# A change to a kernel

A Trainium2 kernel in raw Bass. Each change is traced through the code before it is run; then its result is given, and at the end why.

## The inputs

From the reference program:

~~~python
kernel_name = 'mk_early_fusion_d2_tok_img1024_r4_2afa81'
~~~

The reference program's inputs, by name, type and shape:

~~~text
x: float32 [8, 256, 256, 1]
txt: float32 [8, 32, 256]
L0_tok_Wa: float32 [1024, 1]
L0_tok_ba: float32 [1]
L0_tok_Wd1: float32 [3072, 3]
L0_tok_bd1: float32 [3]
L0_tok_Wd2: float32 [12288, 3]
L0_tok_bd2: float32 [3]
L0_tok_Wd3: float32 [49152, 3]
L0_tok_bd3: float32 [3]
L0_attn_Wq: float32 [256, 256]
L0_attn_bq: float32 [256]
L0_attn_Wk: float32 [256, 256]
L0_attn_bk: float32 [256]
L0_attn_Wv: float32 [256, 256]
L0_attn_bv: float32 [256]
L0_ffn_router_weight: float32 [8, 256]
L0_ffn_correction_bias: float32 [8]
L0_ffn_w_gate: float32 [8, 256, 128]
L0_ffn_w_up: float32 [8, 256, 128]
L0_ffn_w_down: float32 [8, 128, 256]
L0_ffn_sw_gate: float32 [256, 128]
L0_ffn_sw_up: float32 [256, 128]
L0_ffn_sw_down: float32 [128, 256]
L1_attn_Wq: float32 [256, 256]
L1_attn_bq: float32 [256]
L1_attn_Wk: float32 [64, 256]
L1_attn_bk: float32 [64]
L1_attn_Wv: float32 [64, 256]
L1_attn_bv: float32 [64]
L1_attn_Wo: float32 [256, 256]
L1_attn_bo: float32 [256]
L1_ffn_gate_w: float32 [8, 256]
L1_ffn_lb_bias: float32 [8]
L1_ffn_expert_gate_w: float32 [8, 128, 256]
L1_ffn_expert_up_w: float32 [8, 128, 256]
L1_ffn_expert_down_w: float32 [8, 256, 128]
L1_ffn_shared_gate_w: float32 [256, 256]
L1_ffn_shared_up_w: float32 [256, 256]
L1_ffn_shared_down_w: float32 [256, 256]
~~~

## The kernel

This version passes the check below. Parts that the changes do not touch are left out, as marked.

~~~python
from contextlib import ExitStack
import concourse.bass as bass
from concourse import mybir
ALU = mybir.AluOpType
ACT = mybir.ActivationFunctionType
AX_X = mybir.AxisListType.X
F32 = mybir.dt.float32
F32R = mybir.dt.float32r
ds = bass.ds
P = 128
IMGS = 8
RG = P // IMGS
SIDE = 256
D = 256
KC = D // P
ROWS = SIDE // RG
TXT_T = 2
NT = ROWS + TXT_T
TOK = NT * P
POS = TOK // IMGS
GT = 3
NG = NT // GT
GW = GT * P
REST = NT - GT
NPW = 6
NE = 8
LN_EPS = 1e-5
BIG = 3.0e38
NGQ, HPG, HD = 4, 4, 16
HQ = HPG * POS
KT = 96
NKT = POS // KT
CW = 384
NCH = NGQ * NKT * (HQ // CW)
NU = NCH // 2
NRA, NRB = 4, 5
NQB = 3
NS = NGQ * HQ // P
TILE, MROW = 64, 48
NSH = NS // 2
NAV = NGQ * NKT
ND = 3 * (RG * SIDE // 2 // 2) // 2
NCK = (3 * (RG * SIDE // 2 // 2 + RG * SIDE // 4 // 4 + RG * SIDE // 8 // 8) + RG * SIDE // 8 // 8 - ND) // P
WT_C = NCK * 3 * RG + RG + RG
WCOLS = {0: (9 * KC * P, 9 * KC * P, 9 * D), 1: (10 * KC * P, 10 * KC * P, 10 * D)}
def wait(eng, sem, value):
    if isinstance(value, int) and value <= 0:
        return
    eng.wait_ge(sem, value)
class Own:
    def __init__(self, eng, sem):
        self.eng, self.sem, self.n, self.base = eng, sem, 0, 0
    def __call__(self, ins):
        ins.then_inc(self.sem, 1)
        self.n += 1
    def settle(self):
        self.eng.wait_ge(self.sem, self.base + self.n)
    def loop(self, lo, hi, per, body):
        start = self.base + self.n
        with self.eng.Fori(lo, hi) as i:
            self.base, self.n = start + (i - lo) * per, 0
            body(i)
            assert self.n == per, (self.n, per)
        self.base, self.n = start + (hi - lo) * per, 0
def build(nc, A, out):
# ... lines 66 to 69 left out
    def at(name, shape, dt, off):
        size = 4
        for n in shape[1:]:
            size *= n
        assert off % 32 == 0 and off + size <= end, (name, off, size, end)
        return nc.alloc_sbuf_tensor_at(name, shape, dt, offset=off)
    def keep(name, shape, dt=F32):
        size = 4
        for n in shape[1:]:
            size *= n
        t = at(name, shape, dt, top[0])
        top[0] += (size + 31) // 32 * 32
        return t
# ... lines 83 to 108 left out
    def seq(name, shape, dt=F32, cur=o):
        size = 4
        for n in shape[1:]:
            size *= n
        t = at(name, shape, dt, cur[0])
        cur[0] += (size + 31) // 32 * 32
        return t
    NLV = 3
# ... lines 117 to 120 left out
    hi = [seq(f"hi{n}", [P, 2 * rows[n], cols[n]]) for n in range(NLV)]
    det = [seq(f"det{n}", [P, 3 if n < NLV - 1 else 4, rows[n], cols[n]]) for n in range(NLV)]
    app = [seq(f"app{n}", [P, rows[n], cols[n]])[:, :, :] for n in range(NLV - 1)] + [det[NLV - 1][:, 3]]
    sizes = [3 * rows[n] * cols[n] for n in range(NLV)]
# ... lines 125 to 144 left out
    FW = 3 * 10 * D * 4
# ... lines 146 to 158 left out
    PT = seq("PT", [P, GT, P], cur=wk)
# ... lines 160 to 163 left out
    W_raw, W_h, W_l = [], [], []
    assert wd0_at <= R1 + 2 * FW and R1 + 2 * FW + 4 * sum(WCOLS[0]) <= wd0_end
    for L in range(2):
        n = sum(WCOLS[L])
# ... lines 168 to 171 left out
    def w_part(t, L, part):
        ne = 9 + L
        a = sum(WCOLS[L][:part])
        v = t[:, a:a + WCOLS[L][part]]
        return v.rearrange("p (e k i) -> p e k i", e=ne, k=KC) if part < 2 else v.rearrange("p (e d) -> p e d", e=ne)
    fk = [R1 + 3 * FW]
    xnc = seq("xnc", [P, 2, GT, D], cur=fk)
# ... lines 179 to 191 left out
    QS = [seq(f"QS{p}", [P, NGQ // 2 * HQ], F32R, cur=k1) for p in range(NQB)]
    KS = [seq(f"KS{p}", [P, NGQ // 2 * POS], F32R, cur=k1) for p in range(NQB)]
    PR = seq("PR", [P, (NRA + NRB) * 3, CW], cur=k1)
    VA = [seq(f"VA{p}", [P, NKT, NGQ, 32], cur=k1) for p in range(2)]
# ... lines 196 to 198 left out
    MX = seq("MX", [P, 2, P], cur=k1)
# ... lines 200 to 203 left out
    SW = NGQ * HPG * POS // P
# ... lines 205 to 219 left out
    PS = ctx.enter_context(nc.psum_tensor("PS", [P, 8, 512], F32))
    scrH = nc.dram_tensor("scrH", (IMGS, P, 3, POS), F32, kind="Internal").ap()
    scrL = nc.dram_tensor("scrL", (IMGS, P, 3, POS), F32, kind="Internal").ap()
    scrS = nc.dram_tensor("scrS", (IMGS, HPG, NGQ, POS), F32, kind="Internal").ap()
    scrR = nc.dram_tensor("scrR", (IMGS, HPG, NGQ, POS), F32, kind="Internal").ap()
    scrM = nc.dram_tensor("scrM", (IMGS, 2, NS, P), F32, kind="Internal").ap()
    S = {}
    def sem(name):
        if name not in S:
            S[name] = ctx.enter_context(nc.semaphore(name))
        return S[name]
    names = """d_x0 d_x1 t_det t_T t_ev t_acc d_txt d_const d_masks d_wd d_wD d_bias d_qkv d_small d_w0 d_w10 d_w11 d_a1 d_wo d_out
# ... lines 232 to 236 left out
        e_const e_a1h e_a1 e_bo
        e_pr e_prev e_split e_oh e_ol e_q0 e_in0 e_in1 e_in2 e_in3 e_vt e_va e_s e_mx e_mT e_msplit e_mout e_min0 e_min1
        e_st e_exp e_avt e_yr e_so e_sums e_ro e_rb e_rec e_y e_yt e_sb e_yl e_hi3
        g_wo g_res""".split()
# ... lines 241 to 251 left out
    def group_ps(bank):
        return PS[:, bank:bank + 2, :].rearrange("p b (t c) -> p (b t) c", t=2)[:, 0:GT, :]
    def img(t, i):
        return t.rearrange("p (j c) -> p j c", j=NT)[:, :, ds(i * RG, RG)]
    def stack_in(eng, i, a):
        q = slice(0, HPG if i == 0 else 2 * HPG)
        eng.wait_ge(s["e_oh"], 16 * (i + 1))
        wait(eng, s["e_st"], (i - 2) * NU)
        for n in range(2):
            stack_queries(eng, i, a, n, q).then_inc(s[f"e_in{a + 2 * (i % 2)}"], 16)
        for n in (0, 2):
            stack_keys(eng, i, a, n).then_inc(s[f"e_in{a + 2 * (i % 2)}"], 16)
        eng.wait_ge(s["e_ol"], 16 * (i + 1))
        stack_queries(eng, i, a, 2, q).then_inc(s[f"e_in{a + 2 * (i % 2)}"], 16)
        stack_keys(eng, i, a, 1).then_inc(s[f"e_in{a + 2 * (i % 2)}"], 16)
    def stack_rest(eng, a):
        for n in range(3):
            stack_queries(eng, 0, a, n, slice(HPG, 2 * HPG)).then_inc(s["e_q0"], 16)
    def stack_queries(eng, i, a, n, q):
        r = TILE * a + n * HD
        return eng.dma_start(QS[i % NQB][r:r + HD, :].bitcast(F32).rearrange("d (h q) -> d h q", h=8)[:, q, :],
                             (scrH, scrH, scrL)[n][i, :, a, :].rearrange("(h d) q -> d h q", d=HD)[:, q, :])
    def stack_keys(eng, i, a, n):
        r = TILE * a + n * HD
        return eng.dma_start(KS[i % NQB][r:r + HD, :].bitcast(F32).rearrange("d (g q) -> d g q", g=2),
                             (scrH, scrL, scrH)[n][i, a * 2 * HD:(a + 1) * 2 * HD, 2, :].rearrange("(g d) q -> d g q", d=HD))
    @block.sync
    def _(sp):
# ... lines 280 to 302 left out
        def minus_ones(p):
            for a in range(2):
                r = TILE * a + MROW
                sp.dma_start(KS[p][r:r + 2, :].bitcast(F32), neg1[:, :]).then_inc(s["d_wo"], 16)
        def stack_out(i):
            sp.wait_ge(s["e_hi3"], 3 * (i + 1))
            sp.dma_start(scrH[i], qh[:, :, :].bitcast(F32)).then_inc(s["e_oh"], 16)
            sp.wait_ge(s["e_split"], 3 * (i + 1))
            sp.dma_start(scrL[i], ql[:, :, :].bitcast(F32)).then_inc(s["e_ol"], 16)
        def max_out(i, b):
            sp.wait_ge(s["e_msplit"], 2 * i + b + 1)
            for n, src in enumerate((Mh, Ml)):
                sp.dma_start(scrM[i, n, b * NSH:(b + 1) * NSH], src[:, b].bitcast(F32)).then_inc(s["e_mout"], 16)
        def max_in(i, b):
            sp.wait_ge(s["e_mout"], 32 * (2 * i + b + 1))
            for a in range(2):
                r, c = TILE * a + MROW, b * NSH + a * (NSH // 2)
                sp.dma_start(QS[i % NQB][r:r + 2, b * HQ:(b + 1) * HQ].bitcast(F32),
                             scrM[i, :, c:c + NSH // 2].rearrange("n c r -> n (c r)")).then_inc(s[f"e_min{b}"], 16)
# ... lines 322 to 330 left out
        for it in range(1, IMGS + 2):
            if live(it, 0) and it > 1:
                stack_out(it)
            if live(it, 2):
                max_out(it - 2, 1)
                max_in(it - 2, 1)
            if live(it, 0) and it > 1:
                for a in range(2):
                    stack_in(sp, it, a)
            if live(it, 1):
                max_out(it - 1, 0)
                max_in(it - 1, 0)
# ... lines 343 to 352 left out
    def _(pool):
# ... lines 354 to 365 left out
        def l0(i):
            pool.wait_ge(s["b_aqk"], 2 * i + 1)
            wait(pool, s["b_d2"], i)
            nc.gpsimd.tensor_tensor(qs[:, :], qsq[:, 0], qsq[:, 1], ALU.add)
            pool.wait_ge(s["b_aqk"], 2 * i + 2)
            nc.gpsimd.tensor_tensor(ks[:, :], ksq[:, 0], ksq[:, 1], ALU.add).then_inc(s["b_qs"], 1)
            pool.wait_ge(s["b_xn"], i + 1)
            for t in range(GT):
                nc.gpsimd.tensor_tensor(h[:, ds(i * GT + t, 1), :].squeeze(1), h[:, ds(i * GT + t, 1), :].squeeze(1), bv0[:, :], ALU.add).then_inc(s["b_hb"], 1)
            pool.wait_ge(s["w_hi0"], i + 1)
            nc.gpsimd.tensor_tensor(W_l[0][:, ds(i * n0, n0)], W_raw[0][:, ds(i * n0, n0)], W_h[0][:, ds(i * n0, n0)].bitcast(F32), ALU.subtract).then_inc(s["w_split0"], 1)
# ... lines 377 to 384 left out
        def low_halves(i):
            for m in range(3):
                pool.wait_ge(s["e_hi3"], 3 * i + m + 1)
                if m == 0:
                    wait(pool, s["e_ol"], 16 * i)
                nc.gpsimd.tensor_tensor(ql[:, m], qf[i % 2][:, m], qh[:, m].bitcast(F32), ALU.subtract).then_inc(s["e_split"], 1)
# ... lines 391 to 405 left out
        def divide(i):
            pool.wait_ge(s["e_rb"], 16 * 2 * HPG * (i + 1))
            nc.gpsimd.tensor_tensor(recb[:, :, :], yr[i % 3][:, :, :], recb[:, :, :], ALU.mult).then_inc(s["e_y"], 1)
            pool.wait_ge(s["e_y"], i + 1)
            for q in range(NGQ // 2):
                nc.gpsimd.tensor_tensor(img(yT[:, q, :], i), recb[:, 2 * q, :].rearrange("p (j c) -> p j c", j=NT),
                                        recb[:, 2 * q + 1, :].rearrange("p (j c) -> p j c", j=NT), ALU.add).then_inc(s["e_yt"], 1)
        for it in range(1, IMGS + 3):
            if live(it, -1):
                low_halves(it + 1)
            if live(it, 4) and not late_image(it - 4):
                divide(it - 4)
            if 3 <= it < 6:
# ... lines 419 to 427 left out
    def _(act):
        A_ = nc.scalar.activation
# ... lines 430 to 445 left out
        def std(a, n):
            roots[0] += 1
            act.wait_ge(s["var_ready"], roots[0])
            A_(rstd[:, a:a + n], mt[:, 0, a:a + n], ACT.Sqrt).then_inc(s["std_ready"], 1)
        std(0, GT)
        n0 = sum(WCOLS[0]) // NG
        def ln_hi(i):
            act.wait_ge(s["b_T"], i + 1)
            wait(act, s["b_v"], i)
            A_(xwh[:, :, :].rearrange("p k (t c) -> p t k c", t=GT), group_ps(2).rearrange("p t (k c) -> p t k c", k=KC), ACT.Copy).then_inc(s["b_hi"], 1)
        def l0(i, prev, cur, nxt):
# ... lines 457 to 472 left out
            if cur:
                if isinstance(i, int) and i == 0:
                    act.wait_ge(s["d_w0"], 16)
                A_(W_h[0][:, ds(i * n0, n0)], W_raw[0][:, ds(i * n0, n0)], ACT.Copy).then_inc(s["w_hi0"], 1)
# ... lines 477 to 490 left out
        def high(c, g, bank):
            act.wait_ge(s[f"{c}_T"], g + 1)
            A_(xTh[:, :, ds(g * GW, GW)].rearrange("p k (t c) -> p t k c", t=GT), group_ps(bank).rearrange("p t (k c) -> p t k c", k=KC), ACT.Copy).then_inc(s[f"{c}_hi"], 1)
        def logits(L, g, b, bank):
            act.wait_ge(s[f"f{L}_lg"], g + 1)
            A_(lgT[:, b], PS[0:NE, bank, 0:GW], ACT.Copy).then_inc(s[f"f{L}_lgT"], 1)
        def prep(c, off, L=None):
            for g in range(NG):
                high(c, g, g % 2 * 2 + off)
                if g == 1:
                    std(REST, GT)
                if L is not None and g:
                    logits(L, g - 1, (g - 1) % 2, 6)
            if L is not None:
                logits(L, NG - 1, 1, 6)
        def sigmoid(L, bank):
            if L == 0:
                act.wait_ge(s["f0_lgt"], NG)
                A_(sc[:, :, :], PS[:, bank, 0:NT * NE].rearrange("p (j e) -> p j e", e=NE), ACT.Sigmoid).then_inc(s["f0_sig"], 1)
            else:
                act.wait_ge(s["f1_lraw"], 1)
                A_(sc[:, :, :], sc[:, :, :], ACT.Sigmoid).then_inc(s["f1_sig"], 1)
        def experts(L, gu):
            ne = 9 + L
            def body(r):
                for k in range(gu * ne):
                    n = r * (gu * ne) + k
                    b = k % 2
                    act.wait_ge(s[f"f{L}_gu"], n + 1)
                    A_(sg[:, b], PS[:, b, 0:GW], ACT.Silu).then_inc(s[f"f{L}_silu"], 1)
                    act.wait_ge(s[f"f{L}_mul"], n + 1)
                    wait(act, s[f"f{L}_dn"], n - 1)
                    A_(ah[:, b], aa[:, b], ACT.Copy).then_inc(s[f"f{L}_ah"], 1)
# ... lines 524 to 534 left out
        def ring_free(G, ring, a):
            if G >= ring:
                act.wait_ge(s["e_avt"], values_done(G - ring, a))
        def high_part(i, m):
            act.wait_ge(s["e_prev"], 3 * i + m + 1)
            if m == 0:
                wait(act, s["e_oh"], 16 * i)
                wait(act, s["e_split"], 3 * i)
            A_(qh[:, m], qf[i % 2][:, m], ACT.Copy).then_inc(s["e_hi3"], 1)
        def turn(it):
            for U in range(NU):
                for k, n in y_at(U - 1):
                    if live(it, k):
                        y_raw(it - k, n)
                if U - 1 == VT_U and live(it, 1):
                    i = it - 1
                    if i == 0:
                        act.wait_ge(s["e_const"], 3)
                    act.wait_ge(s["e_vt"], i + 1)
                    wait(act, s["e_avt"], (i - 1) * NAV)
                    for kt in range(NKT):
                        ins = A_(VA[i % 2][0:KT, kt, :, :].rearrange("p (a x) (b d) -> p a (x b) d", x=2, b=2)[:, :, 0:4:3, :],
                                 PS[0:KT, 7, kt * P + 64:kt * P + P].rearrange("p (a b d) -> p a b d", a=2, b=2), ACT.Copy)
                    ins.then_inc(s["e_va"], 1)
                if live(it, 2):
                    i = it - 2
                    act.wait_ge(s["e_st"], i * NU + U + 1)
                    G = (i * NU + U) // 3
                    if U % 3 == 0:
                        ring_free(G, NRA, 0)
                        ring_free(G, NRB, 1)
                    ca, cb = ring_at(G, 0) + U % 3, ring_at(G, 1) + U % 3
                    b = 2 * (U % 2)
                    A_(PR[0:KT, ca:cb + 1:cb - ca, :], PS[0:KT, b:b + 2, 0:CW], ACT.Exp).then_inc(s["e_exp"], 1)
                if U - 1 in PR_U and live(it, -1) and it > 0:
                    high_part(it + 1, PR_U.index(U - 1))
                if live(it, 3) and not late_image(it - 3):
                    i = it - 3
                    if U in SUM_U:
                        b = SUM_U.index(U)
                        act.wait_ge(s["e_yr"], NGQ * (i + 1))
                        r = 0 if b else HD
                        act.dma_start(scrS[i, :, b::2], yr[i % 3][r:P:32, b::2, :]).then_inc(s["e_so"], 16)
                    if U == SM_U:
                        act.wait_ge(s["e_so"], 32 * (i + 1))
                        wait(act, s["e_rec"], i)
                        act.dma_start(sm[:, :], scrS[i].rearrange("h g q -> (h g q)").rearrange("(p c) -> p c", c=SW)).then_inc(s["e_sums"], 16)
                    if U == RO_U:
                        act.wait_ge(s["e_rec"], i + 1)
                        act.dma_start(scrR[i].rearrange("h g q -> (h g q)").rearrange("(p c) -> p c", c=SW), rec[:, :]).then_inc(s["e_ro"], 16)
                if live(it, 4) and not late_image(it - 4) and U in RB_U:
                    inverses_in(it - 4, RB_U.index(U))
        def inverses_in(i, n):
            hh, b = divmod(n, 2)
            if n == 0:
                act.wait_ge(s["e_ro"], 16 * (i + 1))
                wait(act, s["e_yt"], NGQ // 2 * i)
            r = 32 * hh + HD * b
            act.dma_start(recb[r:r + HD, b::2, :], scrR[i, hh, b::2].unsqueeze(0).broadcast_to([HD, NGQ // 2, POS])).then_inc(s["e_rb"], 16)
        def y_raw(i, n):
            act.wait_ge(s["e_avt"], NAV * i + NKT * (n + 1))
            wait(act, s["e_y"], i - 2)
            A_(yr[i % 3][:, Y_G[n]], PS[:, 6, 0:POS], ACT.Copy).then_inc(s["e_yr"], 1)
# ... lines 598 to 603 left out
        for it in range(1, IMGS + 3):
# ... lines 605 to 621 left out
    def _(dve):
        V = nc.vector
# ... lines 624 to 638 left out
        def invert(a, n):
            roots[0] += 1
            dve.wait_ge(s["std_ready"], roots[0])
            own(V.reciprocal(rstd[:, a:a + n], rstd[:, a:a + n]))
            own.settle()
        src = x_in[:, :, :]
        for n in range(NLV):
            sv4 = src.rearrange("p r (c t) -> p r c t", t=2)
            for a in range(2 if n == 0 else 1):
                z = slice(a * ROWS // 2, (a + 1) * ROWS // 2) if n == 0 else slice(None)
                if n == 0:
                    dve.wait_ge(s[f"d_x{a}"], 16)
# ... lines 651 to 658 left out
            if n == NLV - 1:
                V.tensor_tensor(app[n], lv[:, :, 0, :], lv[:, :, 1, :], ALU.add).then_inc(s["t_det"], 1)
            else:
                own(V.tensor_tensor(app[n], lv[:, :, 0, :], lv[:, :, 1, :], ALU.add))
                own.settle()
# ... lines 664 to 701 left out
        for n in (2, 1, 0):
# ... lines 703 to 711 left out
            own.settle()
            dst = app[n - 1][:, :, :] if n else h[:, 0:ROWS, :]
            dv = dst.rearrange("p r (c t) -> p r c t", t=2)
            own(V.tensor_tensor(dv[:, :, :, 0], lo[n][:, :, :], hi[n][:, :, :], ALU.add))
# ... lines 716 to 719 left out
        def bn(j, tile):
            return V.bn_stats(stats[:, ds(j, 1), :].squeeze(1), tile)
# ... lines 722 to 725 left out
        def normalise(dst, j):
            return V.tensor_scalar(dst, h[:, ds(j, 1), :].squeeze(1), mv[:, ds(j, 1), 0:1].squeeze(1),
                                   rstd[:, ds(j, 1)], ALU.subtract, ALU.mult)
        def xn_group(i):
            wait(dve, s["b_T"], i)
            for t in range(GT):
                ins = normalise(xn[:, t], i * GT + t)
            ins.then_inc(s["b_xn"], 1)
        def ln_lo(i):
            dve.wait_ge(s["b_hi"], i + 1)
            V.tensor_tensor(xwl[:, :, :].rearrange("p k (t c) -> p t k c", t=GT), group_ps(2).rearrange("p t (k c) -> p t k c", k=KC),
                            xwh[:, :, :].rearrange("p k (t c) -> p t k c", t=GT).bitcast(F32), ALU.subtract).then_inc(s["b_x"], 1)
        def l0(i, prev, cur, nxt):
# ... lines 739 to 764 left out
            if prev:
                if not cur:
                    own.settle()
                for t in range(GT):
# ... lines 769 to 796 left out
        def xn_(c, g, buf):
            for t in range(GT):
                ins = normalise(buf[:, t], g * GT + t)
            ins.then_inc(s[f"{c}_xn"], 1)
        def low(c, g, bank):
            dve.wait_ge(s[f"{c}_hi"], g + 1)
            V.tensor_tensor(xTl[:, :, ds(g * GW, GW)].rearrange("p k (t c) -> p t k c", t=GT), group_ps(bank).rearrange("p t (k c) -> p t k c", k=KC),
                            xTh[:, :, ds(g * GW, GW)].rearrange("p k (t c) -> p t k c", t=GT).bitcast(F32), ALU.subtract).then_inc(s[f"{c}_lo"], 1)
        def prep(c, buf, off):
            for g in range(NG):
                low(c, g, g % 2 * 2 + off)
                if g + 2 == NG - 1:
                    invert(REST, GT)
                if g + 2 < NG:
                    xn_(c, g + 2, buf[:, g % 2])
        def bias_logits():
            dve.wait_ge(s["f1_lgt"], NG)
            V.tensor_tensor(sc[:, :, :], PS[:, 7, 0:NT * NE].rearrange("p (j e) -> p j e", e=NE),
                            lb1[:, :].unsqueeze(1).broadcast_to([P, NT, NE]), ALU.add).then_inc(s["f1_lraw"], 1)
        def compare(L):
            if L == 0:
# ... lines 818 to 841 left out
                key = sv
            else:
                dve.wait_ge(s["f1_sig"], 1)
                key = sc
# ... lines 846 to 874 left out
        def average():
            dve.wait_ge(s["f1_sum"], 1)
            own(V.tensor_scalar(t1[:, 0, :], PS[:, 7, 0:NE], 1.0, None, ALU.max))
            own.settle()
            own(V.reciprocal(t1[:, 1, :], t1[:, 0, :]))
            own.settle()
            own(V.tensor_tensor(t1[:, 2, :], PS[:, 7, NE:2 * NE], t1[:, 1, :], ALU.mult))
            own.settle()
            own(V.tensor_tensor(cmb[:, :, 0:NE], t2[:, :, :], t1[:, 2:3, :].broadcast_to([P, NT, NE]), ALU.mult))
            own.settle()
        def experts(L, gu, before_last=None):
            ne = 9 + L
            per = gu * ne
            def gated(n, k):
                b = k % 2
                dve.wait_ge(s[f"f{L}_silu"], n + 1)
                wait(dve, s[f"f{L}_ah"], n - 1)
                V.tensor_tensor(aa[:, b], sg[:, b], PS[:, 2 + b, 0:GW], ALU.mult).then_inc(s[f"f{L}_mul"], 1)
            def low(n, k):
                b = k % 2
                dve.wait_ge(s[f"f{L}_ah"], n + 1)
                wait(dve, s[f"f{L}_dn"], n - 1)
                V.tensor_tensor(al[:, b], aa[:, b], ah[:, b].bitcast(F32), ALU.subtract).then_inc(s[f"f{L}_al"], 1)
            def tile_stats(n, g, t):
                dve.wait_ge(s["f0_acc"], n + 1 - t)
                bn(g * GT + t, h[:, ds(g * GT + t, 1), :].squeeze(1)).then_inc(s["f0_st"], 1)
            def accumulate(n, g, e, k):
                b = 4 + 2 * (k % 2)
                dve.wait_ge(s[f"f{L}_dn"], n + 1)
                wait(dve, s[f"f{L}_acc"], n)
                for t in range(GT):
                    hj = h[:, ds(g * GT + t, 1), :].squeeze(1)
                    ins = V.scalar_tensor_tensor(out=hj, in0=PS[:, b + t // 2, (t % 2) * D:(t % 2) * D + D],
                                                 scalar=cmb[:, ds(g * GT + t, 1), e:e + 1].squeeze(1), in1=hj, op0=ALU.mult, op1=ALU.add)
                ins.then_inc(s[f"f{L}_acc"], 1)
            def body(r, first=False):
                for k in range(per):
                    n = r * per + k
                    if first and k == 0:
                        compare(L)
                    gated(n, k)
                    if first and k == 1 and L == 1:
                        average()
                    low(n, k)
                    if first and k == 0:
                        weigh(L)
                    g = r * gu + (k - 1) // ne
                    if not first or k >= 1:
                        accumulate(n - 1, g, (k - 1) % ne, (k - 1) % per)
                    if L == 0 and (k - 1) % ne < GT and (not first or k >= 1 + ne):
                        tile_stats(n - 2, g - 1, (k - 1) % ne)
            assert per % 2 == 0
            body(0, True)
            with dve.Fori(1, NG // gu) as r:
                body(r)
            if before_last is not None:
                before_last()
            accumulate(NG * ne - 1, NG - 1, ne - 1, per - 1)
            dve.wait_ge(s[f"f{L}_acc"], NG * ne)
        def ahead(c, buf):
            invert(0, REST)
            xn_(c, 0, buf[:, 0])
            xn_(c, 1, buf[:, 1])
        ahead("c", xnc)
        l0(NG, True, False, False)
        own.settle()
        moments(REST, GT)
        prep("c", xnc, 2)
        def before_last():
            dve.wait_ge(s["f0_st"], REST)
            moments(0, REST)
            ahead("e", xn1)
        experts(0, 2, before_last)
        for t in range(GT):
            own(bn(REST + t, h[:, REST + t, :]))
        own.settle()
        moments(REST, GT)
        prep("e", xn1, 0)
        def query_rows(i, m):
            dve.wait_ge(s["e_pr"], 3 * i + m + 1)
            wait(dve, s["e_split"], 3 * (i - 1))
            if m == 2:
                wait(dve, s["e_vt"], i - 1)
            V.tensor_scalar(qf[i % 2][:, m], PS[:, project_bank(i, m), 0:POS], bq1[:, m:m + 1], (0.25, 0.25, 1.0)[m], ALU.add, ALU.mult).then_inc(s["e_prev"], 1)
        def turn(it):
            for U in range(NU):
                k, c = s_at(U)
                if live(it, k):
                    i, hf = it - k, c // (NSH // 2)
                    dve.wait_ge(s["e_s"], NSH * i + c + 1)
                    if i == 0 and c == 0:
                        dve.wait_ge(s["e_const"], 2)
                    if c % (NSH // 2) == 0:
                        wait(dve, s["e_mT"], 2 * i - 1 + hf)
                    b, z = max_bank(it, c), c % (NSH // 2)
                    V.tensor_reduce(MX[:, hf, z:z + NSH // 2 + 1:NSH // 2], PS[:, b:b + 2, 0:POS], AX_X, ALU.max).then_inc(s["e_mx"], 1)
                if U in PR_U and live(it, -1) and it > 0:
                    query_rows(it + 1, PR_U.index(U))
                for i, b in maxima_at(it, U):
                    dve.wait_ge(s["e_mT"], 2 * i + b + 1)
                    wait(dve, s["e_mout"], 32 * (2 * i + b - 1))
                    own(V.tensor_copy(Mh[:, b], PS[0:NSH, 7, 0:P]))
                    own.settle()
                    V.tensor_tensor(Ml[:, b], PS[0:NSH, 7, 0:P], Mh[:, b].bitcast(F32), ALU.subtract).then_inc(s["e_msplit"], 1)
                if U == REC_U and live(it, 3) and not late_image(it - 3):
                    i = it - 3
                    dve.wait_ge(s["e_sums"], 16 * (i + 1))
                    wait(dve, s["e_ro"], 16 * i)
                    V.reciprocal(rec[:, :], sm[:, :]).then_inc(s["e_rec"], 1)
                for c in late_at(it, U):
                    i, n = late(c)
                    g = Y_G[n]
                    b = (qf[0][:, 0], qf[0][:, 1], qf[0][:, 2], qf[1][:, 0])[g]
                    if c == 0:
                        dve.wait_ge(s["e_split"], 3 * IMGS)
                    dve.wait_ge(s["e_sb"], c + 1)
                    own(V.reciprocal(b, PS[:, 4 + c % 2, 0:POS]))
                    own.settle()
                    dve.wait_ge(s["e_yr"], NGQ * i + n + 1)
                    V.scalar_tensor_tensor(out=b, in0=yr[i % 3][:, g], scalar=halves[:, g % 2:g % 2 + 1], in1=b, op0=ALU.mult, op1=ALU.mult)\
                        .then_inc(s["e_yl"], 1)
                    if g % 2:
                        a = (qf[0][:, 0], qf[0][:, 2])[g // 2]
                        dve.wait_ge(s["e_yl"], late_done(c) - 1)
                        V.tensor_tensor(img(yT[:, g // 2, :], i), a.rearrange("p (j c) -> p j c", j=NT), b.rearrange("p (j c) -> p j c", j=NT), ALU.add)\
                            .then_inc(s["e_yl"], 1)
        for m in range(6):
            query_rows(m // 3, m % 3)
        for it in range(1, IMGS + 3):
            turn(it)
        dve.wait_ge(s["e_bo"], NT)
        dve.wait_ge(s["e_pr"], 3 * IMGS)
        def residual(g):
            z = slice(g * GT, g * GT + GT)
            dve.wait_ge(s["g_wo"], g + 1)
            V.tensor_tensor(h[:, z, :], group_ps(2 * (g % 3)), h[:, z, :], ALU.add).then_inc(s["g_res"], 1)
            dve.wait_ge(s["g_res"], g + 1)
            for t in range(GT):
                own(bn(g * GT + t, h[:, g * GT + t, :]))
        def low_weights(c):
            z = slice(c * n1, c * n1 + n1)
            dve.wait_ge(s["w_hi1"], c + 1)
            V.tensor_tensor(W_l[1][:, z], W_raw[1][:, z], W_h[1][:, z].bitcast(F32), ALU.subtract).then_inc(s["w_split1"], 1)
        def ready_rows(g):
            wait(dve, s["p_T"], g - 1)
            xn_("p", g, xnp[:, g % 2])
        for g in range(NG):
            residual(g)
        own.settle()
        moments(0, NT)
        n1 = sum(WCOLS[1]) // NG
        for c in range(NPW, NG):
            low_weights(c)
        invert(0, NT)
        ready_rows(0)
        ready_rows(1)
        for g in range(NG):
            low("p", g, 2 * (g % 3))
            if g + 2 < NG:
                ready_rows(g + 2)
        bias_logits()
        experts(1, 3)
    @block.tensor
    def _(pe):
        M = nc.tensor.matmul
        def split3(out_, pairs, start=True, stop=True):
            n = len(pairs)
            for c, (wh, wl, xh, xl) in enumerate(pairs):
                M(out_, wh, xh, start=(start and c == 0), stop=False)
                M(out_, wl, xh, start=False, stop=False)
                ins = M(out_, wh, xl, start=False, stop=(stop and c == n - 1))
            return ins
        def warm_up(n):
            for _ in range(n):
                M(PS[:, 6, 0:GW].rearrange("p (t c) -> p t c", t=GT), ones[:, :], same_img[:, :].unsqueeze(1).broadcast_to([P, GT, P]), start=True, stop=True)
        def det_transposes(j):
            pe.wait_ge(s["t_det"], (1, 1, 2, 5, 10)[j])
            flat = [det[n][:, :, :, :].rearrange("p b r c -> p (b r c)") for n in range(NLV)]
            n0, n1 = (sizes[0] - ND) // P, sizes[1] // P
            for c in range(4 * j, 4 * j + 4):
                at_ = flat[0][:, c * P:c * P + P] if c < n0 else flat[1][:, (c - n0) * P:(c - n0) * P + P] if c < n0 + n1 \
                    else flat[2][:, (c - n0 - n1) * P:(c - n0 - n1) * P + P]
                ins = nc.tensor.transpose(PS[:, j, c % 4 * P:c % 4 * P + P], at_, ident[:, :])
            ins.then_inc(s["t_T"], 1)
        def det_dots(j):
            pe.wait_ge(s["t_ev"], j + 1)
            n0, n1 = (sizes[0] - ND) // P, sizes[1] // P
            for c in range(4 * j, 4 * j + 4):
                a, first, last = (96, 0, n0 - 1) if c < n0 else (48, n0, n0 + n1 - 1) if c < n0 + n1 else (0, n0 + n1, n0 + n1 + 1)
                ins = M(PS[:, 6, a:a + 48], detT[:, c * P:c * P + P], wT[:, c * 48:c * 48 + 48], start=(c == first), stop=(c == last))
            if j == NCK // 4 - 1:
                ins = M(PS[:, 6, 144:144 + RG], detT[:, (NCK - 1) * P:NCK * P], wT[:, NCK * 48:NCK * 48 + RG], start=True, stop=True)
                ins.then_inc(s["t_acc"], 1)
        pe.wait_ge(s["d_const"], 16 * 3)
        det_transposes(0)
        pe.wait_ge(s["d_wd"], 16)
        for j in range(1, NCK // 4):
            det_transposes(j)
            det_dots(j - 1)
        det_dots(NCK // 4 - 1)
        pe.wait_ge(s["dots_ready"], 1)
        M(PS[:, 7, 0:10], same_img[:, :], lg[:, :], start=True, stop=True).then_inc(s["dots_sum"], 1)
        def transposes(i):
            pe.wait_ge(s["b_xn"], i + 1)
            wait(pe, s["b_dqk"], 2 * i)
            for t in range(GT):
                for k in range(KC):
                    c = (t % 2) * D + k * P
                    ins = nc.tensor.transpose(PS[:, 2 + t // 2, c:c + P], xn[:, t, k * P:k * P + P], ident[:, :])
            ins.then_inc(s["b_T"], 1)
        def l0(i, prev, cur, nxt):
            if cur:
                pe.wait_ge(s["b_x"], i + 1)
                wait(pe, s["b_res"], i - 1)
                for m in range(4):
                    c = (m % 2) * P
                    ins = split3(PS[:, m, 0:GW], [(qkv_h[:, m // 2, k, c:c + P], qkv_l[:, m // 2, k, c:c + P], xwh[:, k], xwl[:, k]) for k in range(KC)])
                ins.then_inc(s["b_qk"], 1)
# ... lines 1093 to 1132 left out
            l0(i, True, True, True)
        l0(NG - 1, True, True, False)
        l0(NG, True, False, False)
        def transpose_group(c, g, buf, bank):
            pe.wait_ge(s[f"{c}_xn"], g + 1)
            for t in range(GT):
                for k in range(KC):
                    at_ = (t % 2) * D + k * P
                    ins = nc.tensor.transpose(PS[:, bank + t // 2, at_:at_ + P], buf[:, t, k * P:k * P + P], ident[:, :])
            ins.then_inc(s[f"{c}_T"], 1)
        def router(L, c, g, bank):
            pe.wait_ge(s[f"{c}_lo"], g + 1)
            pe.wait_ge(s[f"{c}_hi"], g + 1)
            wait(pe, s[f"f{L}_lgT"], g)
            split3(PS[0:NE, bank, 0:GW], [(rwh[L][:, k], rwl[L][:, k], xTh[:, k, ds(g * GW, GW)], xTl[:, k, ds(g * GW, GW)]) for k in range(KC)])\
                .then_inc(s[f"f{L}_lg"], 1)
        def router_back(L, g, b, bank):
            pe.wait_ge(s[f"f{L}_lgT"], g + 1)
            for t in range(GT):
                c = (g * GT + t) * NE
                ins = nc.tensor.transpose(PS[:, bank, c:c + NE], lgT[:, b, t * P:t * P + P], ident[0:NE, 0:NE])
            ins.then_inc(s[f"f{L}_lgt"], 1)
        def prep(c, buf, off, L):
            for g in range(NG):
                if g > 1:
                    pe.wait_ge(s[f"{c}_lo"], g - 1)
                transpose_group(c, g, buf[:, g % 2], g % 2 * 2 + off)
                if g:
                    router(L, c, g - 1, 6)
                if g > 1:
                    router_back(L, g - 2, g % 2, 7)
            router(L, c, NG - 1, 6)
            router_back(L, NG - 2, 0, 7)
            router_back(L, NG - 1, 1, 7)
        def keep_warm(n):
            for _ in range(n):
                M(PS[:, 4, 0:GW], a1h[:, 0, 0:P], a1h[:, 1, :], start=True, stop=True)
        def rows_for_images():
            pe.wait_ge(s["e_a1h"], 1)
            pe.wait_ge(s["f0_acc"], NG * 9 - 1)
            keep_warm(12)
            for g in range(NG):
                if g > 1:
                    pe.wait_ge(s["e_lo"], g - 1)
                transpose_group("e", g, xn1[:, g % 2], g % 2 * 2)
                if g:
                    keep_warm(WARM_E[g - 1])
        def experts(L, gu):
            ne = 9 + L
            per = gu * ne
            Gh, Gl = w_part(W_h[L], L, 0), w_part(W_l[L], L, 0)
            Uh, Ul = w_part(W_h[L], L, 1), w_part(W_l[L], L, 1)
            Dh, Dl = w_part(W_h[L], L, 2), w_part(W_l[L], L, 2)
            def gate_up(n, g, e, k):
                b = k % 2
                wait(pe, s[f"f{L}_mul"], n - 1)
                xs = [(xTh[:, c, ds(g * GW, GW)], xTl[:, c, ds(g * GW, GW)]) for c in range(KC)]
                split3(PS[:, b, 0:GW], [(Gh[:, e, c], Gl[:, e, c], *xs[c]) for c in range(KC)])
                split3(PS[:, 2 + b, 0:GW], [(Uh[:, e, c], Ul[:, e, c], *xs[c]) for c in range(KC)]).then_inc(s[f"f{L}_gu"], 1)
            def down(n, e, k):
                b = k % 2
                pe.wait_ge(s[f"f{L}_al"], n + 1)
                wait(pe, s[f"f{L}_acc"], n - 1)
                for t in range(GT):
                    c = slice(t * P, t * P + P)
                    ins = split3(PS[:, 4 + 2 * b + t // 2, (t % 2) * D:(t % 2) * D + D], [(ah[:, b, c], al[:, b, c], Dh[:, e], Dl[:, e])])
                ins.then_inc(s[f"f{L}_dn"], 1)
            def body(r, first=False):
                for k in range(per):
                    n = r * per + k
                    gate_up(n, r * gu + k // ne, k % ne, k)
                    if L == 1 and first and k == 2:
                        pe.wait_ge(s["f1_tot"], 1)
                        M(PS[:, 7, 0:2 * NE], ones[:, :], tot[:, :], start=True, stop=True).then_inc(s["f1_sum"], 1)
                    if not first or k >= 1:
                        down(n - 1, (k - 1) % ne, (k - 1) % per)
            body(0, True)
            with pe.Fori(1, NG // gu) as r:
                body(r)
            down(NG * ne - 1, ne - 1, per - 1)
        pe.wait_ge(s["rw_split0"], 2)
        prep("c", xnc, 2, 0)
        pe.wait_ge(s["w_split0"], NG)
        experts(0, 2)
        rows_for_images()
        last = [None]
        def wait_misc():
            if last[0] is not None:
                wait(pe, s[last[0][0]], last[0][1])
        def project(i, m):
            bank = project_bank(i, m)
            if i > 1:
                wait_misc()
                last[0] = ("e_prev", 3 * i + m + 1)
            split3(PS[:, bank, 0:POS].rearrange("p (j c) -> p j c", j=NT),
                   [(a1h[:, k, m * P:m * P + P], a1l[:, k, m * P:m * P + P], img(xTh[:, k, :], i), img(xTl[:, k, :], i)) for k in range(KC)]).then_inc(s["e_pr"], 1)
        def scores(i, U):
            g, kt, cc = U // 9, U % 9 // 3, U % 3
            for a in range(2):
                r = slice(TILE * a, TILE * a + MROW + 2)
                ins = M(PS[0:KT, 2 * (U % 2) + a, 0:CW], KS[i % NQB][r, g * POS + kt * KT:g * POS + kt * KT + KT],
                        QS[i % NQB][r, g * HQ + cc * CW:g * HQ + cc * CW + CW], start=True, stop=True, tile_position=(TILE * a, 0))
            ins.then_inc(s["e_st"], 1)
        def row_scores(i, c, bank):
            g = c // (NSH // 2)
            for a in range(2):
                r = slice(TILE * a, TILE * a + MROW)
                ins = M(PS[:, bank + a, 0:POS], QS[i % NQB][r, c * P:c * P + P], KS[i % NQB][r, g * POS:g * POS + POS],
                        start=True, stop=True, tile_position=(TILE * a, 0))
            ins.then_inc(s["e_s"], 1)
        def values(i, n, kt):
            half, a = n // 2, n % 2
            G = i * NU // 3 + half * NKT + kt
            pe.wait_ge(s["e_exp"], 3 * G + 3)
            if n == 0 and kt == 0:
                pe.wait_ge(s["e_va"], i + 1)
                pe.wait_ge(s["e_const"], 4)
            if kt == 0:
                wait(pe, s["e_yr"], NGQ * i + n)
            c0 = ring_at(G, a)
            for hh in range(HPG):
                ins = M(PS[32 * hh:32 * hh + 32, 6, 0:POS], VA[i % 2][:, kt, Y_G[n], :],
                        PR[:, c0:c0 + 3, :].rearrange("p c w -> p (c w)")[:, hh * POS:hh * POS + POS],
                        start=(kt == 0), stop=(kt == NKT - 1), tile_position=(0, 32 * hh))
            ins.then_inc(s["e_avt"], 1)
        def keep_busy(n, bank=6):
            for _ in range(n):
                M(PS[:, bank, 0:GW], xTh[:, 0, 0:P], xTh[:, 1, 0:GW], start=True, stop=True)
        def turn(it):
            for U in range(NU):
                keep_busy(busy_at(it, U))
                if live(it, 2):
                    i = it - 2
                    if U == 0:
                        pe.wait_ge(s["e_min0"], 32 * (i + 1))
                        if it == 2:
                            pe.wait_ge(s["d_wo"], 16 * (1 + 2 * NQB))
                            pe.wait_ge(s["e_mx"], NSH + S_LEAD)
                    if U == NU // 2:
                        pe.wait_ge(s["e_min1"], 32 * (i + 1))
                    wait(pe, s["e_exp"], i * NU + U - 1)
                    scores(i, U)
                k, c = s_at(U)
                if live(it, k):
                    i = it - k
                    if c == 0:
                        for a in range(2):
                            pe.wait_ge(s[f"e_in{a + 2 * (i % 2)}"], 16 * 6 * (i // 2 + 1))
                        if i == 0:
                            pe.wait_ge(s["e_prev"], 6)
                    if i == 0 and c == NSH // 2:
                        pe.wait_ge(s["e_q0"], 16 * 6)
                    wait(pe, s["e_mx"], NSH * i + c - (1 if early(it) else 0))
                    row_scores(i, c, max_bank(it, c))
                for k, n, kt in av_at(U):
                    if live(it, k):
                        values(it - k, n, kt)
                if U in PR_U and live(it, -1) and it > 0:
                    project(it + 1, PR_U.index(U))
                if U == VT_U and live(it, 1):
                    pe.wait_ge(s["e_prev"], 3 * it)
                    wait_misc()
                    for kt in range(NKT):
                        ins = nc.tensor.transpose(PS[0:KT, 7, kt * P:kt * P + P], qf[(it - 1) % 2][:, 2, kt * KT:kt * KT + KT], ident[:, :])
                    ins.then_inc(s["e_vt"], 1)
                    last[0] = ("e_va", it)
                for c in late_at(it, U):
                    i, n = late(c)
                    pe.wait_ge(s["e_yr"], NGQ * i + n + 1)
                    if c == 0:
                        pe.wait_ge(s["e_mx"], NSH * IMGS)
                    if c >= 2:
                        pe.wait_ge(s["e_yl"], late_done(c - 2))
                    M(PS[:, 4 + c % 2, 0:POS], spread[:, Y_G[n] % 2], yr[i % 3][:, Y_G[n]], start=True, stop=True).then_inc(s["e_sb"], 1)
                for i, b in maxima_at(it, U):
                    pe.wait_ge(s["e_mx"], NSH * i + NSH // 2 * (b + 1))
                    wait_misc()
                    nc.tensor.transpose(PS[:, 7, 0:P], MX[:, b], ident[:, :]).then_inc(s["e_mT"], 1)
                    last[0] = ("e_msplit", 2 * i + b + 1)
                if it >= IMGS - 1:
                    if late_busy(it, U):
                        wait_misc()
                    keep_busy(late_busy(it, U), 7)
        pe.wait_ge(s["e_a1"], 1)
        pe.wait_ge(s["e_lo"], NG)
        pe.wait_ge(s["e_hi"], NG)
        for m in range(6):
            project(m // 3, m % 3)
        pe.wait_ge(s["e_prev"], 6)
        warm_up(WARM)
        last[0] = ("e_prev", 6)
        for it in range(1, IMGS + 3):
            turn(it)
        warm_up(6)
        pe.wait_ge(s["e_yt"], NGQ // 2 * (IMGS - NLATE))
        pe.wait_ge(s["e_yl"], (NGQ + 2) * NLATE)
        def out_project(g):
            wait(pe, s["g_res"], g - 2)
            for t in range(GT):
                j = g * GT + t
                b = 2 * (g % 3) + t // 2
                for q in range(NGQ // 2):
                    ins = M(PS[:, b, (t % 2) * D:(t % 2) * D + D], yT[:, q, j * P:j * P + P], wo[:, q, :], start=(q == 0), stop=(q == NGQ // 2 - 1))
            ins.then_inc(s["g_wo"], 1)
        def late_transposes(g):
            if g < 3:
                pe.wait_ge(s["g_res"], NG)
            else:
                pe.wait_ge(s["p_lo"], g - 2)
            transpose_group("p", g, xnp[:, g % 2], 2 * (g % 3))
        for g in range(NG):
            out_project(g)
        warm_up(WARM_P)
        late_transposes(0)
        late_transposes(1)
        for g in range(NG):
            router(1, "p", g, 6)
            if g + 2 < NG:
                late_transposes(g + 2)
            if g:
                router_back(1, g - 1, (g - 1) % 2, 7)
        router_back(1, NG - 1, 1, 7)
        pe.wait_ge(s["w_split1"], NG)
        experts(1, 3)
    ctx.close()
PR_U = [7, 12, 16]
VT_U = 8
MT_U = [11, 3]
SUM_U, SM_U, REC_U, RO_U, RB_U = [9, 10], 14, 16, 17, list(range(4, 12))
WARM_P = 12
WARM_E = [22, 5, 5, 5, 9]
S_LEAD = -2
NLATE = 2
LATE = [(0, 4), (0, 7), (0, 10), (0, 13), (0, 16), (1, 0), (1, 4), (1, 8)]
WARM = 10
Y_G = [0, 2, 1, 3]
AV_U = [9, 10, 11, 13, 14, 15, 18, 19, 20, 22, 23, 24]
def s_at(U):
    c = S_LEAD + U
    return (1, c) if c >= 0 else (2, c + NSH)
def maxima_at(it, U):
    return [(it - 1 - b, b) for b in range(2) if MT_U[b] == U and live(it, 1 + b)]
def busy_at(it, U):
    if it == 1:
        return 2 if U < MT_U[0] else 1 + U % 2
    return 2 if it == 2 and U < AV_U[0] else 0
def av_at(U):
    return [(k, m // NKT, m % NKT) for k in (3, 2) for m in range(NAV) if AV_U[m] == U + (k - 2) * NU]
def y_at(U):
    return [(k, n) for k, n, kt in av_at(U) if kt == NKT - 1]
def ring_at(G, a):
    return 3 * (NRA + G % NRB if a else G % NRA)
def values_done(G, a):
    i, z = divmod(G, 2 * NKT)
    return i * NAV + z // NKT * 2 * NKT + a * NKT + z % NKT + 1
def late_image(i):
    return i >= IMGS - NLATE
def late(c):
    i, n = divmod(c, NGQ)
    return IMGS - NLATE + i, n
def late_at(it, U):
    return [c for c in range(NLATE * NGQ) if LATE[c] == (it - IMGS - 1, U)]
def late_done(c):
    i, n = divmod(c, NGQ)
    return (NGQ + 2) * i + (1, 2, 4, 6)[n]
def late_busy(it, U):
    if IMGS - 1 <= it <= IMGS:
        return 4 if U in PR_U else 0
    return (1 if U in AV_U else 3) if it == IMGS + 1 and U > MT_U[1] else 0
def early(it):
    return it < 2
def max_bank(it, c):
    return (4, 0)[c % 2] if early(it) else 4
def project_bank(i, m):
    return ((2, 3, 7), (4, 5, 6))[i][m] if i < 2 else 7
def live(it, back):
    return 0 <= it - back < IMGS
def kernel(x, txt, L0_tok_Wa, L0_tok_ba, L0_tok_Wd1, L0_tok_bd1, L0_tok_Wd2, L0_tok_bd2, L0_tok_Wd3, L0_tok_bd3,
           L0_attn_Wq, L0_attn_bq, L0_attn_Wk, L0_attn_bk, L0_attn_Wv, L0_attn_bv,
           L0_ffn_router_weight, L0_ffn_correction_bias, L0_ffn_w_gate, L0_ffn_w_up, L0_ffn_w_down,
           L0_ffn_sw_gate, L0_ffn_sw_up, L0_ffn_sw_down,
           L1_attn_Wq, L1_attn_bq, L1_attn_Wk, L1_attn_bk, L1_attn_Wv, L1_attn_bv, L1_attn_Wo, L1_attn_bo,
           L1_ffn_gate_w, L1_ffn_lb_bias, L1_ffn_expert_gate_w, L1_ffn_expert_up_w, L1_ffn_expert_down_w,
           L1_ffn_shared_gate_w, L1_ffn_shared_up_w, L1_ffn_shared_down_w):
    import numpy as np
    import concourse.bacc as bacc
    from concourse.bass_utils import run_bass_kernel_spmd
    f = lambda a: np.asarray(a)
    arr = {}
    arr["x"] = f(x).reshape(P, ROWS, SIDE)
    arr["txt"] = f(txt).reshape(IMGS, TXT_T, RG, D).transpose(0, 2, 1, 3).reshape(P, TXT_T, D)
    parts = []
    for n, w in enumerate((L0_tok_Wd3, L0_tok_Wd2, L0_tok_Wd1)):
        r, c = ROWS >> (n + 1), SIDE >> (n + 1)
        w = f(w).reshape(3, RG, r, c, 3).transpose(0, 2, 3, 4, 1).reshape(3 * r * c, 3, RG)
        if not parts:
            w, fine = w[:-ND], w[-ND:]
            arr["wD"] = np.tile(fine.transpose(2, 1, 0), (IMGS, 1, 1))
        parts.append(w.reshape(-1, 3 * RG))
    wa = f(L0_tok_Wa).reshape(RG, (ROWS // 8) * (SIDE // 8)).T
    half = wa.shape[0]
    parts.append(np.zeros((half, 3 * RG), np.float32))
    cols = np.concatenate(parts, 0).reshape(NCK, P, 3 * RG).transpose(1, 0, 2).reshape(P, -1)
    last = np.concatenate([np.zeros((P - half, RG), np.float32), wa], 0)
    arr["wT"] = np.concatenate([cols, last, (np.arange(P)[:, None] % RG == np.arange(RG)[None, :]).astype(np.float32)], 1)
    arr["lbias"] = np.concatenate([f(L0_tok_bd1), f(L0_tok_bd2), f(L0_tok_bd3), f(L0_tok_ba)])[None]
    p = np.arange(P)
    consts = np.zeros((P, 3, P), np.float32)
    consts[:, 0] = np.eye(P)
    consts[:, 1] = p[:, None] // RG == p[None, :] // RG
    consts[:, 2] = np.where(p[:, None] % RG == p[None, :] % RG, 0.0, BIG)
    arr["consts"] = consts
    arr["spread"] = np.stack([p[:, None] == p[None, :] // 32 * 32 + r for r in (HD, 0)], 1).astype(np.float32)
    arr["halves"] = np.stack([p // HD % 2 == b for b in range(2)], 1).astype(np.float32)
    def rows_in(w):
        return w.reshape(KC, P, w.shape[-1]).transpose(1, 0, 2)
    arr["qkv0"] = np.stack([rows_in(f(w).T) for w in (L0_attn_Wq, L0_attn_Wk, L0_attn_Wv)], 1)
    arr["bqk0"] = np.stack([f(L0_attn_bq)[:P], f(L0_attn_bq)[P:], f(L0_attn_bk)[:P], f(L0_attn_bk)[P:]], 1)
    arr["bv0"] = f(L0_attn_bv)[None]
    arr["cb0"] = f(L0_ffn_correction_bias)[None]
    arr["lb1"] = f(L1_ffn_lb_bias)[None]
    arr["bo1"] = f(L1_attn_bo)[None]
    arr["rw0"] = rows_in(f(L0_ffn_router_weight).T)
    arr["rw1"] = rows_in(f(L1_ffn_gate_w).T)
    def ffn(gate, up, down):
        ge = lambda w: w.reshape(w.shape[0], KC, P, P).transpose(2, 0, 1, 3).reshape(P, -1)
        return np.concatenate([ge(gate), ge(up), down.transpose(1, 0, 2).reshape(P, -1)], 1)
    arr["w0"] = ffn(np.concatenate([f(L0_ffn_w_gate), f(L0_ffn_sw_gate)[None]]),
                    np.concatenate([f(L0_ffn_w_up), f(L0_ffn_sw_up)[None]]),
                    np.concatenate([f(L0_ffn_w_down), f(L0_ffn_sw_down)[None]]))
    two = lambda w: w.reshape(2, P, D)
    arr["w1"] = ffn(np.concatenate([f(L1_ffn_expert_gate_w), two(f(L1_ffn_shared_gate_w))]).transpose(0, 2, 1),
                    np.concatenate([f(L1_ffn_expert_up_w), two(f(L1_ffn_shared_up_w))]).transpose(0, 2, 1),
                    np.concatenate([f(L1_ffn_expert_down_w), f(L1_ffn_shared_down_w).reshape(D, 2, P).transpose(1, 0, 2)]).transpose(0, 2, 1))
    arr["a1"] = rows_in(np.concatenate([f(L1_attn_Wq), f(L1_attn_Wk), f(L1_attn_Wv)]).T)
    arr["bq1"] = np.stack([f(L1_attn_bq)[:P], f(L1_attn_bq)[P:], np.concatenate([f(L1_attn_bk), f(L1_attn_bv)])], 1)
    arr["wo1"] = f(L1_attn_Wo).T.reshape(NGQ // 2, 2, HPG, HD, D).transpose(2, 1, 3, 0, 4).reshape(P, NGQ // 2, D)
    nc = bacc.Bacc("TRN2", target_bir_lowering=False, num_devices=1)
    ins, A = {}, {}
    for name, a in arr.items():
        a = np.ascontiguousarray(a)
        ins["in_" + name] = a
        A[name] = nc.dram_tensor("in_" + name, a.shape, mybir.dt.from_np(a.dtype), kind="ExternalInput").ap()
    out = nc.dram_tensor("out_tokens", (P, NT, D), F32, kind="ExternalOutput").ap()
    build(nc, A, out)
    got = run_bass_kernel_spmd(nc, [ins], core_ids=[0]).results[0]["out_tokens"]
    y = np.asarray(got).reshape(IMGS, RG, NT, D)
    image = y[:, :, :ROWS].reshape(IMGS, SIDE, D)
    text = y[:, :, ROWS:].transpose(0, 2, 1, 3).reshape(IMGS, TXT_T * RG, D)
    return np.concatenate([image, text], 1)
~~~

## The check

Each version is built for the chip and then run in the instruction-level simulator with its race detector on. The run must end, and the outputs must be finite and agree with the reference within bounds. A version can fail by a data race, a semaphore race, a deadlock, NaN or inf, wrong values, a read of memory that it has not written, or a refusal by the build. The simulator fills memory that was never written with NaN and refuses most reads of bytes that still belong to an earlier tile. The race detector takes semaphore waits and drains, with what follows from them, as order. Queue order serves between TensorE's matmuls and transposes, except in the row-tile case below; on another engine it does not order a compute instruction's write after an earlier compute instruction's read, whatever the distance. It also counts as data races, when nothing orders them, two engines on one PSUM bank and 32-partition quadrant, reads included; two matmuls from different row tiles of one tiling mode into one bank and quadrant; and two Pool instructions in which different Q7 cores both read or both write the same 16 partitions, the cores being counted from each operand's start partition. A wait on an engine's compute instruction covers its earlier compute instructions. Most reads of SBUF or PSUM bytes last written under another tensor's name are refused, padding included.

## Change 1, to the kernel above

~~~diff
--- before.py
+++ after.py
@@ -968,7 +968,7 @@
                         wait(dve, s["e_mT"], 2 * i - 1 + hf)
                     b, z = max_bank(it, c), c % (NSH // 2)
                     V.tensor_reduce(MX[:, hf, z:z + NSH // 2 + 1:NSH // 2], PS[:, b:b + 2, 0:POS], AX_X, ALU.max).then_inc(s["e_mx"], 1)
-                if U in PR_U and live(it, -1) and it > 0:
+                if U in PR_U and live(it, -1) and not early_rows(it + 1, PR_U.index(U)):
                     query_rows(it + 1, PR_U.index(U))
                 for i, b in maxima_at(it, U):
                     dve.wait_ge(s["e_mT"], 2 * i + b + 1)
@@ -998,7 +998,7 @@
                         dve.wait_ge(s["e_yl"], late_done(c) - 1)
                         V.tensor_tensor(img(yT[:, g // 2, :], i), a.rearrange("p (j c) -> p j c", j=NT), b.rearrange("p (j c) -> p j c", j=NT), ALU.add)\
                             .then_inc(s["e_yl"], 1)
-        for m in range(6):
+        for m in range(8):
             query_rows(m // 3, m % 3)
         for it in range(1, IMGS + 3):
             turn(it)
@@ -1221,7 +1221,9 @@
                 wait(pe, s[last[0][0]], last[0][1])
         def project(i, m):
             bank = project_bank(i, m)
-            if i > 1:
+            if i == 2 and early_rows(i, m):
+                pe.wait_ge(s["e_prev"], m + 1)
+            elif i > 1:
                 wait_misc()
                 last[0] = ("e_prev", 3 * i + m + 1)
             split3(PS[:, bank, 0:POS].rearrange("p (j c) -> p j c", j=NT),
@@ -1287,7 +1289,7 @@
                 for k, n, kt in av_at(U):
                     if live(it, k):
                         values(it - k, n, kt)
-                if U in PR_U and live(it, -1) and it > 0:
+                if U in PR_U and live(it, -1) and not early_rows(it + 1, PR_U.index(U)):
                     project(it + 1, PR_U.index(U))
                 if U == VT_U and live(it, 1):
                     pe.wait_ge(s["e_prev"], 3 * it)
@@ -1316,9 +1318,8 @@
         pe.wait_ge(s["e_a1"], 1)
         pe.wait_ge(s["e_lo"], NG)
         pe.wait_ge(s["e_hi"], NG)
-        for m in range(6):
+        for m in range(8):
             project(m // 3, m % 3)
-        pe.wait_ge(s["e_prev"], 6)
         warm_up(WARM)
         last[0] = ("e_prev", 6)
         for it in range(1, IMGS + 3):
@@ -1359,12 +1360,12 @@
 VT_U = 8
 MT_U = [11, 3]
 SUM_U, SM_U, REC_U, RO_U, RB_U = [9, 10], 14, 16, 17, list(range(4, 12))
-WARM_P = 12
+WARM_P = 7
 WARM_E = [22, 5, 5, 5, 9]
 S_LEAD = -2
 NLATE = 2
 LATE = [(0, 4), (0, 7), (0, 10), (0, 13), (0, 16), (1, 0), (1, 4), (1, 8)]
-WARM = 10
+WARM = 5
 Y_G = [0, 2, 1, 3]
 AV_U = [9, 10, 11, 13, 14, 15, 18, 19, 20, 22, 23, 24]
 def s_at(U):
@@ -1404,7 +1405,9 @@
 def max_bank(it, c):
     return (4, 0)[c % 2] if early(it) else 4
 def project_bank(i, m):
-    return ((2, 3, 7), (4, 5, 6))[i][m] if i < 2 else 7
+    return ((2, 3, 7), (4, 5, 6))[i][m] if i < 2 else 2 + m if early_rows(i, m) else 7
+def early_rows(i, m):
+    return i < 2 or (i == 2 and m < 2)
 def live(it, back):
     return 0 <= it - back < IMGS
 def kernel(x, txt, L0_tok_Wa, L0_tok_ba, L0_tok_Wd1, L0_tok_bd1, L0_tok_Wd2, L0_tok_bd2, L0_tok_Wd3, L0_tok_bd3,
~~~

### Trace

1. The diff in order.
 - DVE `turn`: the guard `it > 0` becomes `not early_rows(it + 1, ...)`; this touches qf and `e_prev`.
 - DVE prologue: `range(6)` becomes `range(8)`, which adds `query_rows(2,0)` and `query_rows(2,1)`.
 - PE `project`: a new branch waits on `e_prev` at `m + 1` for the early rows of image 2.
 - PE `turn`: the same guard change.
 - PE prologue: `range(8)`, and `pe.wait_ge(s["e_prev"], 6)` is removed ahead of `warm_up(WARM)`.
 - Constants: WARM_P 12 to 7, WARM 10 to 5.
 - `project_bank` gives banks 2 and 3 for (2,0) and (2,1); `early_rows` is new.

2. Constants. NT = 16 + 2 = 18, TOK = 2304, POS = 288, GW = 384, NG = 6. HQ = 1152, NS = 4·1152/128 = 36, NSH = 18, NCH = 4·3·3 = 36... with HQ/CW = 3 and NKT = 3, so NU = 18. `AV_U` entries above 17 fall in the next iteration through `av_at`.

3. Are the projections issued exactly once on each side? PE prologue: m = 0..7 gives (0,0..2), (1,0..2), (2,0), (2,1). At it=1, `early_rows(2,0)` and `early_rows(2,1)` are true, so U=7 and U=12 are skipped, and U=16 runs (2,2). At it=2, image 3 runs all three. The last is it=6, image 7; it=7 gives `live(7,-1)` false. DVE uses the same guards. `e_pr` reaches 24 = 3·IMGS, which `dve.wait_ge(s["e_pr"], 3 * IMGS)` expects. The counts agree. Loops start at it=1, so dropping `it > 0` changes nothing.

4. Banks 2 and 3. `project(2,0)` writes bank 2 again. Bank 2 last held `project(0,0)`, read by `query_rows(0,0)`, which makes `e_prev` 1. The branch waits `m + 1` = 1. For (2,1): bank 3 was read by `query_rows(0,1)`, `e_prev` 2, and the wait is 2. On the read side, `query_rows(2,0)` waits `e_pr` 7 and `query_rows(2,1)` waits 8, the increments of those projects. Both directions are ordered.

5. Do later writers of banks 2 and 3 come after the DVE reads? In it=1, row scores use `max_bank` (4,0), that is banks 4-5 and 0-1. The first `scores` is at it=2: U=0 takes banks 0-1, U=1 takes 2-3. Before U=0 the PE waits `e_mx` at 18 - 2 = 16. Those increments come from DVE reductions after `query_rows(2,1)` in program order, and a wait covers the earlier DVE instructions. That place is safe.

6. qf slots. `query_rows(2,m)` overwrites `qf[0][:, m]` for m = 0, 1. Readers of the old contents are ACT `high_part(0,m)` and Pool `low_halves(0)`. The DVE line `wait(dve, s["e_split"], 3 * (i - 1))` waits for 3, meaning all three subtractions of image 0. Each of them waited `e_hi3`, so the ACT reads are behind it too. The PE reads `qf[0][:, 2]` in the value transposes, but m = 2 of image 2 stays in the turn with its `e_vt` wait of 1. Nothing is overwritten early.

7. Can the DVE wait on `e_split` 3 lock up in the prologue? Image 0's subtractions need `e_hi3` 3, which needs `e_prev` 3, already given. The prologue calls of `high_part` and `low_halves` on ACT and Pool are in lines left out; the loops begin at image 2, so images 0 and 1 must be handled before them. Printed lines show no dependence of image 0's halves on DVE work after `query_rows(1,2)`. No cycle appears.

8. The removed wait. It stood between the last prologue projection and `warm_up(WARM)`. `warm_up` writes `PS[:, 6, 0:GW]` on all 128 partitions, five times. What last lived in bank 6? `project_bank(1,2)` = 6, so `project(1,2)` left the third projection of image 1 there. Its reader is `query_rows(1,2)`: it waits `e_pr` 6, reads `PS[:, 6, 0:288]` and makes `e_prev` 6.

9. What now orders the five warm-up matmuls after that read? PE order after `project(1,2)`: wait `e_prev` 1, `project(2,0)`, wait `e_prev` 2, `project(2,1)`, then `warm_up(5)`. `e_prev` 2 covers only `query_rows(0,0)` and `(0,1)`; the read of bank 6 is the sixth on the DVE. The assignment `last[0] = ("e_prev", 6)` waits for nothing until a `wait_misc` call. The PE block around this point is printed in full, so no other wait is hidden.

10. Does a later wait arrive in time? In `turn(1)`, U=0 begins with `keep_busy(2)`, also into bank 6. U=0 and U=1 have no live row scores, since `s_at(0)` gives back 2. The first `e_prev` 6 wait is at U=2, c=0, in `if i == 0`. By then warm-up and the keep-busy matmuls of U=0, 1 and 2 have all been issued. Bank 6, all four quadrants, is written by TensorE and read by VectorE with nothing between them.

11. Could timing close it? Twelve matmuls of 288 columns in the two extra projections probably give the DVE time to finish its short read, so the values may survive. That is distance, not order. The Trainium skill's page on PSUM says hardware does not arbitrate a TensorE write against a VectorE access in one bank and quadrant, and asks for a semaphore guard by bank and quadrant. The detector counts only waits and drains. The same unordered pair is also a plain write after read over the same bytes.

12. Other places. Bank 4 and 5 reads of image 1 (`e_prev` 4 and 5) are covered by the U=2 wait of 6 before row scores write bank 4. `wait_misc` before the transposes at U=8 waits 6, covering bank 7 from (0,2). WARM_P only shortens a chain of matmuls in bank 6. These are clean.

13. Weighing. Slot reuse, banks 2 and 3 and the counts all hold; the removed wait was the guard on bank 6. The conflict between `warm_up` and `query_rows(1,2)` is unordered on every schedule and comes early in the attention stage. A data race report is forecast, ahead of any value effect.

Verdict before the run: it fails with a data race (chance of passing: 4 in 100).

### Result

The version failed with a data race.

~~~text
PsumBankConflict: PSUM bank conflict (core 0): DVE READ(PS) and the earlier PE WRITE(PS) both use PSUM bank 6, partitions 0-31, and nothing orders them: the earlier instruction is PE instruction #1811 and engine DVE is only synchronized with PE instructions through #1795.
Prior Instruction I-6483 :  PE Matmult out=[dt.float32@PS_set+3072:[[4096, 128], [1, 384]]] in=[dt.float32@same_img_53_set:[[128, 128], [0, 3], [1, 128]], dt.float32@ones_57_set:[[128, 128], [1, 128]]] start_tensor_calc=True stop_tensor_calc=True tile_size=(128, 128) tile_position=(0, 0) 
Current Instruction I-3566 : DVE TensorScalarPtr wait:S[e_pr]>=6 out=[dt.float32@qf1_150_set+576:[[864, 128], [1, 288]]] in=[dt.float32@PS_set+3072:[[4096, 128], [1, 288]], dt.float32@bq1_65_set+2:[[3, 128], [1, 1]], 1] op0=AluOpType.add reverse0=False op1=AluOpType.mult reverse1=False apply_transpose=False is_tensor_scalar_addr=False is_scalar_tensor_tensor=False is_tensor_tensor_scan=False negate_second_output=False  update:S[e_prev]++1
  Fi
~~~

## Trying a fix

Steps 8 to 11 found it. `PS_set+3072` is bank 6 (6·512); the 384-column PE #1811 is a `warm_up` matmul. The DVE read waiting `e_pr` 6 into `qf1` offset 576 (2·288) is `query_rows(1,2)`. The repair must make PE await `e_prev` 6 before `warm_up(WARM)`.

~~~diff
--- before.py
+++ after.py
@@ -1321,4 +1321,5 @@
         for m in range(8):
             project(m // 3, m % 3)
+        pe.wait_ge(s["e_prev"], 6)
         warm_up(WARM)
         last[0] = ("e_prev", 6)
~~~

`e_prev` 6 is raised by the bank 6 read itself, so the warm-up and the later `keep_busy` matmuls follow it. The read needs only `e_pr` 6, issued before the new wait, so no cycle arises; counts stay. Both early projections remain ahead of the wait. Banks 2, 3 and 7 and the `qf` slots recount as ordered. The left-out prologue lines on ACT and Pool carry the remaining risk. Chance of passing: 94 in 100.

The patched version passed the check.

The run confirms that the restored wait orders the bank 6 read before the warm-up. The patched version was not run on a chip. The patch cures the fault and keeps both early projections and the shorter `WARM` and `WARM_P`. It gives up one overlap: `warm_up(WARM)` can no longer start before image 1's last prologue read ends. The pass shows no second fault, and the printed code shows no other place to mend.

## Why change 1 failed

The deciding rule is in the check and on the Trainium skill's PSUM page: two engines on one bank and quadrant need an order. By that page, where the two accesses meet in time, the chip raises `PSUM_COLLISION`, and colliding reads mostly return wrong data. A write landing first also overwrites image 1's third projection. A chip is exposed to harm. Before the change, the deleted wait for all six prologue reads protected these lines.

The trace in hindsight. Steps 8 to 10 decided it, and they hold. The counts hold on recounting: `e_pr` ends at 8 + 1 + 15 = 24, NU is 18, the `e_mx` wait is 16, and the two extra projections make 12 matmuls.

One guess did not come true. Step 11 says they "probably give the DVE time to finish its short read"; the message calls the PE write the earlier one, so in the simulator the DVE read came after it.

Step 7 rested on left-out ACT and Pool lines. The patched version passed with only the wait restored, which settles that doubt for the simulator and agrees with steps 3 to 6 and 12 on the counts, banks 2 and 3, and the `qf` slots.

To carry over. When projections are added before a removed semaphore wait, list each PSUM bank that the following matmuls write, warm-up matmuls included, and check that some remaining wait ahead of those matmuls reaches the last VectorE read of that bank; waits placed for other banks may stop at lower values.
